# A change to a kernel

A Trainium2 kernel in raw Bass. Each change is traced through the code before it is run; then its result is given, and at the end why.

## The inputs

From the reference program:

~~~python
kernel_name = 'mk_flamingo_gated_d1_seqx_r2_125b37'
~~~

The reference program's inputs, by name, type and shape:

~~~text
x: float32 [2, 2048, 512]
ctx_1024: float32 [2, 128, 512]
mask_Bx1xSxS2_ik0: int32 [2, 1, 2048, 128]
g_xattn: float32 [1]
g_ffn: float32 [1]
L0_xattn_w_q: float32 [512, 512]
L0_xattn_w_k: float32 [512, 512]
L0_xattn_w_v: float32 [512, 512]
L0_xattn_w_o: float32 [512, 512]
L0_ffn_w_gate: float32 [1408, 512]
L0_ffn_w_up: float32 [1408, 512]
L0_ffn_w_down: float32 [512, 1408]
~~~

## The kernel

This version passes the check below. Parts that the changes do not touch are left out, as marked.

~~~python
from contextlib import ExitStack
import concourse.bass as bass
from concourse import mybir
F32 = mybir.dt.float32
F16 = mybir.dt.float16
BF16 = mybir.dt.bfloat16
I32 = mybir.dt.int32
ALU = mybir.AluOpType
ACT = mybir.ActivationFunctionType
AX = mybir.AxisListType.X
P = 128
D = 512
DC = D // P
# ... lines 14 to 27 left out
QSTEPS = 8
def flamingo_layer(nc, x, ctx_in, mask, gates, proj, w_all, out):
    NT = x.shape[0] // P
    NB, KEYS, _ = ctx_in.shape
    TPB = NT // NB
    NU = w_all.shape[0]
    UI = NU // 3
    HID = UI * P
    assert KEYS == P and NU == NT + 1 and TPB % 2 == 0
    def exists(t):
        return not isinstance(t, int) or 0 <= t < NT
    def over_tiles(eng, body):
        for b in range(NB):
            first, end = b * TPB, (b + 1) * TPB
# ... lines 42 to 48 left out
    def batch_before(t, b):
        return b - 1 if isinstance(t, int) and t % TPB == 0 else b
    with ExitStack() as top:
        def sb(name, shape, dt, stack=top):
            return stack.enter_context(nc.sbuf_tensor(name, shape, dt))
        def sem(name):
            return top.enter_context(nc.semaphore(name))
        x1 = sb("x1", [P, NT, D], F32)
        w_hi = sb("w_hi", [P, NU, D], F16)
        w_lo = sb("w_lo", [P, NU, D], F16)
        ident = sb("ident", [P, P], F32)
        gate_raw = sb("gate_raw", [P, 2], F32)
        gate_tanh = sb("gate_tanh", [P, 2], F32)
        gate_mul = sb("gate_mul", [P, 2], F32)
        minus_half = sb("minus_half", [P, 1], F32)
        eps = sb("eps", [P, 1], F32)
        work = sb("work", [P, 4, D], F32)
        xn = sb("xn", [P, 2, D], F32)
# ... lines 67 to 72 stand in the diff
        k_hi, k_lo = (sb(n, [P, DC, NB, KEYS], F16, att) for n in ("k_hi", "k_lo"))
        v_hi, v_lo = (sb(n, [P, NB, D], F16, att) for n in ("v_hi", "v_lo"))
        ident_b = sb("ident_b", [P, P], BF16, att)
        bias = sb("bias", [P, NT, KEYS], BF16, att)
        valid = sb("valid", [P, NT], F32, att)
        ps = top.enter_context(nc.psum_tensor("ps", [P, 8, 512], F32))
        ctx_loaded, mask_loaded, gate_loaded = sem("ctx_loaded"), sem("mask_loaded"), sem("gate_loaded")
        proj_loaded = [sem(f"proj_loaded{m}") for m in range(4)]
        X_PARTS = ((0, 2), (2, TPB), (TPB, NT))
        x_loaded = [sem(f"x_loaded{i}") for i in range(3)]
# ... lines 83 to 85 left out
        zeroed, ident_ready, identb_ready = sem("zeroed"), sem("ident_ready"), sem("identb_ready")
        s_turned, s_hi, s_split = sem("s_turned"), sem("s_hi"), sem("s_split")
        kv_done, kv_hi, kv_split = sem("kv_done"), sem("kv_hi"), sem("kv_split")
        bias_step, gate_step = sem("bias_step"), sem("gate_step")
        with ExitStack() as tmp:
# ... lines 91 to 109 left out
            with nc.Block() as block:
                @block.sync
                def _(sp):
                    sp.dma_start(ctx_raw, ctx_in.rearrange("b p d -> p b d")).then_inc(ctx_loaded, 16)
                    sp.dma_start(gate_raw[:], gates).then_inc(gate_loaded, 16)
                    def load_proj(m):
                        sp.dma_start(raw[:, m * DC:(m + 1) * DC],
                                     proj[m * DC:(m + 1) * DC].rearrange("m p d -> p m d")).then_inc(proj_loaded[m], 16)
# ... lines 118 to 133 left out
                def _(pe):
                    def turn(n):
# ... lines 136 to 139 left out
                        elif n >= NB and (n - NB) % DC == 0:
                            pe.wait_ge(proj_loaded[(n - NB) // DC], 16)
                        if n >= 4:
                            pe.wait_ge(s_split, n - 3)
                        for c in range(DC):
                            last = nc.tensor.transpose(ps[:, n % 4, c * P:(c + 1) * P], src[:, c * P:(c + 1) * P], ident[:])
                        last.then_inc(s_turned, 1)
# ... lines 147 to 149 left out
                    for m in range(DC):
                        s = slice(m * P, (m + 1) * P)
                        terms = [(w[:, c, s], k[:, c, :]) for c in range(DC) for w, k in ((wk_hi, c_hi), (wk_hi, c_lo), (wk_lo, c_hi))]
                        for i, (w, k) in enumerate(terms):
                            last = nc.tensor.matmul(kv[m][0], w, k, start=(i == 0), stop=(i == len(terms) - 1))
                        last.then_inc(kv_done, 1)
                    for b in range(NB):
                        s = slice(b * KEYS, (b + 1) * KEYS)
                        pe.wait_ge(kv_split, b + 1)
                        terms = [(k[:, c, s], w[:, c, :]) for c in range(DC) for k, w in ((c_hi, wv_hi), (c_hi, wv_lo), (c_lo, wv_hi))]
                        for i, (k, w) in enumerate(terms):
                            last = nc.tensor.matmul(kv[DC + b][0], k, w, start=(i == 0), stop=(i == len(terms) - 1))
                        last.then_inc(kv_done, 1)
# ... lines 163 to 165 left out
                def _(act):
                    act.wait_ge(gate_loaded, 16)
                    nc.scalar.activation(gate_tanh[:], gate_raw[:], ACT.Tanh).then_inc(gate_step, 1)
# ... lines 169 to 172 left out
                    def keys_hi(i):
                        act.wait_ge(kv_done, i + 1)
                        nc.scalar.activation(kv[i][1], kv[i][0], ACT.Copy, scale=1.0 / PROJ_SCALE).then_inc(kv_hi, 1)
# ... lines 176 to 182 left out
                def _(dve):
                    def turn_lo(n):
                        dve.wait_ge(s_hi, n + 1)
                        nc.vector.scalar_tensor_tensor(
                            out=turns[n][2], in0=ps[:, n % 4, :].rearrange("p (c n) -> p c n", n=P), scalar=turns[n][3],
                            in1=turns[n][1], op0=ALU.mult, op1=ALU.subtract).then_inc(s_split, 1)
                    def keys_lo(i):
                        dve.wait_ge(kv_hi, i + 1)
                        nc.vector.scalar_tensor_tensor(
                            out=kv[i][2], in0=kv[i][0], scalar=1.0 / PROJ_SCALE, in1=kv[i][1],
                            op0=ALU.mult, op1=ALU.subtract).then_inc(kv_split, 1)
# ... lines 194 to 203 left out
                    nc.vector.tensor_scalar(bias[:], mask_raw, 0.0, NEG, ALU.is_equal, ALU.mult).then_inc(bias_step, 1)
# ... lines 205 to 219 left out
        def inverse_scales(dve, n, bufs, step, base):
            amax, s, s_up, inv = (bufs["small"][:, i, 0:n // BLOCK] for i in range(4))
            dve.wait_ge(step, base + 1)
            nc.vector.tensor_scalar(s_up, amax, SIXTH * DOWN, GUARD * DOWN, ALU.mult, ALU.max).then_inc(step, 1)
            nc.vector.tensor_scalar(s, amax, SIXTH, GUARD, ALU.mult, ALU.max).then_inc(step, 1)
            dve.wait_ge(step, base + 2)
            nc.vector.reciprocal(inv, s_up).then_inc(step, 1)
        def divide(dve, src, bufs, step, count, done):
# ... lines 228 to 232 left out
            nc.vector.tensor_tensor(blocks(v), blocks(src), inv.unsqueeze(2).broadcast_to([P, nb, BLOCK]), ALU.mult).then_inc(done, 1)
# ... lines 234 to 237 left out
        def magic_step(act, n, bufs, divided, count, squared, magic_ready, nth):
            act.wait_ge(divided, count)
            nc.scalar.activation(bufs["sum"][:, 0:n], bufs["v"][:, 0:n], ACT.Square, scale=MAGIC_SQUARE ** 0.5).then_inc(squared, 1)
            act.wait_ge(squared, nth)
            nc.scalar.activation(bufs["magic"][:, 0:n], bufs["sum"][:, 0:n], ACT.Identity, scale=MAGIC,
                                 bias=MAGIC * MAGIC_BASE).then_inc(magic_ready, 1)
# ... lines 244 to 246 left out
        def without_magic(engine, n, bufs, step, count, done):
            engine.wait_ge(step, count)
            engine.tensor_tensor(bufs["v"][:, 0:n], bufs["sum"][:, 0:n], bufs["magic"][:, 0:n], ALU.subtract).then_inc(done, 1)
        def scaled_back(engine, dst, bufs, step, count):
            n = dst.shape[1]
            nb = n // BLOCK
            blocks = lambda a: a.rearrange("p (b k) -> p b k", k=BLOCK)
            v, s = bufs["v"][:, 0:n], bufs["small"][:, 1, 0:nb]
            engine.wait_ge(step, count)
            engine.tensor_tensor(blocks(dst), blocks(v), s.unsqueeze(2).broadcast_to([P, nb, BLOCK]), ALU.mult).then_inc(step, 1)
        def turn_tile(pe, bank, src, n):
            for c in range(n):
                last = nc.tensor.transpose(ps[:, bank, c * P:(c + 1) * P], src[:, c * P:(c + 1) * P], ident[:])
# ... lines 260 to 265 stand in the diff
            nc.vector.bn_stats(f_stats[:, par], x1[:, t, :]).then_inc(f_stats_step, 1)
        def ffn_aggregate(t, par):
            nc.vector.bn_aggr(f_moments[:, par], f_stats[:, par]).then_inc(f_stats_step, 1)
        def ffn_rstd(pool, t, par):
            pool.wait_ge(f_stats_step, 2 * t + 2)
            if not isinstance(t, int) or t >= 2:
# ... lines 272 to 275 left out
        def ffn_normalise(dve, t, par):
            dve.wait_ge(f_rstd_step, 2 * t + 2)
            nc.vector.tensor_scalar(xn[:, par], x1[:, t, :], f_moments[:, par, 0:1], f_rstd[:, par, 1:2],
                                    ALU.subtract, ALU.mult).then_inc(f_xn_ready, 1)
        def ffn_x_scales(dve, t, par):
            dve.wait_ge(f_xn_ready, t + 1)
            scale_steps(dve, xn[:, par], xbufs, fx_step, QSTEPS * t)
        def ffn_x_magic(act, t):
            magic_step(act, D, xbufs, fx_step, QSTEPS * t + 5, fx_squared, fx_magic, t + 1)
        def ffn_x_round(dve, t):
            with_magic(dve, D, xbufs, fx_magic, t + 1, fx_step)
            without_magic(dve, D, xbufs, fx_step, QSTEPS * t + 6, fx_step)
# ... lines 288 to 293 stand in the diff
            wbufs = {n: sb(f"w_{n}", [P, D], F32, tmp) for n in ("v", "sum", "magic")}
            w_small = sb("w_small", [P, 2, 4, D // BLOCK], F32, tmp)
# ... lines 296 to 302 stand in the diff
            inv_den = sb("inv_den", [P, HEADS], F32, tmp)
            prob = work[:].rearrange("p r (c k) -> p r c k", k=KEYS)
            pt_hi, pt_lo = (sb(n, [P, 4, 4, P], F16, tmp) for n in ("pt_hi", "pt_lo"))
            o = sb("o", [P, D], F32, tmp)
            ot_hi, ot_lo = (sb(n, [P, DC, P], F16, tmp) for n in ("ot_hi", "ot_lo"))
            w_loaded = [sem(f"w_loaded{i}") for i in range(2)]
            w_scaled, w_divided, w_raised, w_rounded = sem("w_scaled"), sem("w_divided"), sem("w_raised"), sem("w_rounded")
            w_squared, w_magic, w_turned, w_hi_done, w_split = sem("w_squared"), sem("w_magic"), sem("w_turned"), sem("w_hi_done"), sem("w_split")
            stats_step, rstd_step, xn_ready = sem("stats_step"), sem("rstd_step"), sem("xn_ready")
            x_turned, x_hi_done, x_split = sem("x_turned"), sem("x_hi_done"), sem("x_split")
            q_done, q_hi_done, q_split = sem("q_done"), sem("q_hi_done"), sem("q_split")
            scores_ready, max_ready, exp_done = sem("scores_ready"), sem("max_ready"), sem("exp_done")
            p_turned, p_hi_done, p_split, p_used = sem("p_turned"), sem("p_hi_done"), sem("p_split"), sem("p_used")
            inv_ready, o_ready = sem("inv_ready"), sem("o_ready")
            o_turned, o_hi_done, o_split = sem("o_turned"), sem("o_hi_done"), sem("o_split")
            out_done, x1_done = sem("out_done"), sem("x1_done")
            TURN_X, TURN_W, TURN_O, TURN_P = 0, 1, 2, (3, 4, 5, 6)
            O_BANK, Q_BANK = 6, 7
            def unit_bufs(par):
                return {**wbufs, "small": w_small[:, par]}
            def turn_bank(par, k):
                return 4 + (par + k) % 2
            with nc.Block() as block:
                @block.sync
                def _(sp):
# ... lines 328 to 332 left out
                    with sp.Fori(1, NT // 2) as pair:
                        for par in (0, 1):
                            sp.wait_ge(w_divided, 2 * pair + par - 1)
                            load(2 * pair + par, par)
                    sp.wait_ge(w_divided, NT - 1)
                    load(NT, 0)
                @block.gpsimd
                def _(pool):
                    def rstd_of(t, par, b):
# ... lines 342 to 348 left out
                        nc.gpsimd.tensor_tensor(rstd[:, par, 2:3], rstd[:, par, 1:2], valid[:, bass.ts(t, 1)], ALU.mult).then_inc(rstd_step, 1)
                    def unit_round(u, par):
                        without_magic(pool, D, unit_bufs(par), w_raised, u + 1, w_rounded)
                        if not isinstance(u, int) or u >= 1:
                            pool.wait_ge(w_turned, u)
                        scaled_back(pool, w_f[:], unit_bufs(par), w_rounded, 2 * u + 1)
# ... lines 355 to 362 left out
                    unit_round(NT, 0)
                @block.tensor
                def _(pe):
                    def turn_x(t, bank, par):
                        pe.wait_ge(xn_ready, t + 1)
                        turn_tile(pe, bank, xn[:, par], DC).then_inc(x_turned, 1)
                    def project_q(t):
# ... lines 370 to 376 stand in the diff
                    def score_bias(t, r):
                        if not isinstance(t, int) or t >= 1:
                            pe.wait_ge(exp_done, 4 * (t - 1) + r + 1)
                        nc.tensor.matmul(ps[:, r, :], ident_b[:], bias[:, bass.ts(t, 1), :].broadcast_to([P, 4, KEYS]),
                                         start=True, stop=False, skip_group_check=True)
                    def scores(t, par, b, between):
                        pe.wait_ge(q_split, t + 1)
                        for c in range(DC):
                            between(c)
                            for i, (a, k) in enumerate(((q_hi, k_hi), (q_hi, k_lo), (q_lo, k_hi))):
                                for r in range(4):
                                    s = slice(r * HD, (r + 1) * HD)
                                    last = nc.tensor.matmul(ps[:, r, c * KEYS:(c + 1) * KEYS], a[s, par, c, :], k[s, c, b, :],
                                                            start=False, stop=(c == DC - 1 and i == 2), skip_group_check=True)
                        last.then_inc(scores_ready, 1)
                    def turn_p(t, par, r):
                        pe.wait_ge(exp_done, 4 * t + r + 1)
                        bank = turn_bank(par, TURN_P[r])
# ... lines 395 to 398 left out
                        turn_tile(pe, bank, prob[:, r].rearrange("p c k -> p (c k)"), 4).then_inc(p_turned, 1)
                    def weigh_v(t, b, r):
# ... lines 401 to 403 left out
                        for c in range(4):
                            s = slice((4 * c + r) * HD, (4 * c + r + 1) * HD)
                            for i, (a, v) in enumerate(((pt_hi, v_hi), (pt_hi, v_lo), (pt_lo, v_hi))):
                                last = nc.tensor.matmul(ps[:, O_BANK, s], a[:, r, c, :], v[:, b, s], start=(i == 0), stop=(i == 2))
                        last.then_inc(p_used, 1)
                    def turn_o(t, par_next):
                        pe.wait_ge(o_ready, t + 1)
                        if exists(t + 2):
                            pe.wait_ge(x_split, t + 3)
                        turn_tile(pe, turn_bank(par_next, TURN_O), o, DC).then_inc(o_turned, 1)
                    def project_out(t, half):
                        pe.wait_ge(o_split, t + 1)
                        terms = [(a[:, c, :], w[:, c, :]) for c in range(DC) for a, w in ((ot_hi, wo_hi), (ot_hi, wo_lo), (ot_lo, wo_hi))]
                        n = len(terms) // 2
                        for i in range(half * n, half * n + n):
                            last = nc.tensor.matmul(ps[:, O_BANK, :], *terms[i], start=(i == 0), stop=(i == len(terms) - 1),
                                                    skip_group_check=True)
                        if half == 1:
                            last.then_inc(out_done, 1)
                    def turn_w(u, bank):
                        pe.wait_ge(w_rounded, 2 * u + 2)
                        turn_tile(pe, bank, w_f, DC).then_inc(w_turned, 1)
# ... lines 426 to 462 left out
                    turn_x(0, turn_bank(1, TURN_X), 0)
                    project_q(0)
                    over_tiles(pe, iteration)
                    for r in (2, 3):
                        weigh_v(NT - 1, NB - 1, r)
                    turn_w(NT - 1, turn_bank(0, TURN_W))
# ... lines 469 to 474 stand in the diff
                    def split_hi(src, dst, turned, count, done, scale=1.0):
                        act.wait_ge(turned, count)
                        nc.scalar.activation(dst, src, ACT.Copy, scale=scale).then_inc(done, 1)
                    def turned(bank):
                        return ps[:, bank, :].rearrange("p (c n) -> p c n", n=P)
# ... lines 480 to 486 stand in the diff
                        split_hi(turned(bank), ot_hi[:], o_turned, t + 1, o_hi_done)
                    def weights_hi(u, bank):
                        split_hi(ps[:, bank, :], w_hi[:, u, :], w_turned, u + 1, w_hi_done, W_SCALE)
                    def q_hi_of(t, par):
                        if not isinstance(t, int) or t >= 2:
                            act.wait_ge(scores_ready, t - 1)
                        split_hi(turned(Q_BANK), q_hi[:, par], q_done, t + 1, q_hi_done, Q_SCALE)
                    def exps(t, par, r):
                        act.wait_ge(max_ready, 4 * t + r + 1)
                        if r == 0 and (not isinstance(t, int) or t >= 2):
                            act.wait_ge(inv_ready, t - 1)
                        for c in range(4):
                            h = 4 * c + r
                            last = nc.scalar.activation(prob[:, r, c], ps[:, r, c * KEYS:(c + 1) * KEYS], ACT.Exp,
                                                        bias=neg_max[:, h:h + 1], scale=1.0, accum_out=den[:, par, h:h + 1])
                        last.then_inc(exp_done, 1)
                    def p_hi(t, par, r):
                        if not isinstance(t, int) or t >= 1:
                            act.wait_ge(p_used, 4 * (t - 1) + r + 1)
                        split_hi(turned(turn_bank(par, TURN_P[r])), pt_hi[:, r], p_turned, 4 * t + r + 1, p_hi_done)
                    def iteration(t, par, b):
                        if exists(t + 1):
                            x_hi(t + 1, turn_bank(par, TURN_X))
                        magic_step(act, D, unit_bufs(par), w_divided, t + 1, w_squared, w_magic, t + 1)
# ... lines 511 to 517 left out
                        p_hi(t, par, 1)
                        exps(t, par, 3)
                        if exists(t + 1):
                            q_hi_of(t + 1, 1 - par)
                        p_hi(t, par, 2)
                        p_hi(t, par, 3)
                    nc.scalar.activation(den[:, 0, 0:1], gate_raw[:, 0:1], ACT.Exp)
# ... lines 525 to 534 stand in the diff
                    def split_lo(src, hi, dst, hi_done, count, done, scale=1.0):
                        dve.wait_ge(hi_done, count)
                        nc.vector.scalar_tensor_tensor(out=dst, in0=src, scalar=scale, in1=hi, op0=ALU.mult,
                                                       op1=ALU.subtract).then_inc(done, 1)
# ... lines 539 to 545 stand in the diff
                        split_lo(ps[:, bank, :], w_hi[:, u, :], w_lo[:, u, :], w_hi_done, u + 1, w_split, W_SCALE)
                    def p_lo(t, par, r):
                        split_lo(turned(turn_bank(par, TURN_P[r])), pt_hi[:, r], pt_lo[:, r], p_hi_done, 4 * t + r + 1, p_split)
                    def q_lo_of(t, par):
                        split_lo(turned(Q_BANK), q_hi[:, par], q_lo[:, par], q_hi_done, t + 1, q_split, Q_SCALE)
                    def statistics(t, par):
                        nc.vector.bn_stats(stats[:, par], x1[:, t, :]).then_inc(stats_step, 1)
                    def aggregate(t, par):
                        nc.vector.bn_aggr(moments[:, par], stats[:, par]).then_inc(stats_step, 1)
                    def normalise(t, par):
                        dve.wait_ge(rstd_step, 3 * t + 3)
                        if not isinstance(t, int) or t >= 2:
                            dve.wait_ge(x_turned, t - 1)
                        nc.vector.tensor_scalar(xn[:, par], x1[:, t, :], moments[:, par, 0:1], rstd[:, par, 2:3],
                                                ALU.subtract, ALU.mult).then_inc(xn_ready, 1)
                    def maxima(t, rs):
                        dve.wait_ge(scores_ready, t + 1)
                        for r in rs:
                            dst = neg_max[:].rearrange("p (c r) -> p r c", r=4)[:, r]
                            nc.vector.tensor_reduce(dst, turned(r), AX, ALU.max, negate=True).then_inc(max_ready, 1)
# ... lines 566 to 568 left out
                    def sums(t, par):
# ... lines 570 to 573 left out
                        nc.vector.tensor_tensor(o[:].rearrange("p (h d) -> p h d", d=HD),
                                                ps[:, O_BANK, :].rearrange("p (h d) -> p h d", d=HD),
                                                inv_den[:].unsqueeze(2).broadcast_to([P, HEADS, HD]), ALU.mult).then_inc(o_ready, 1)
                    def residual(t):
                        dve.wait_ge(out_done, t + 1)
                        nc.vector.scalar_tensor_tensor(out=x1[:, t, :], in0=ps[:, O_BANK, :], scalar=gate_mul[:, 0:1],
                                                       in1=x1[:, t, :], op0=ALU.mult, op1=ALU.add).then_inc(x1_done, 1)
# ... lines 581 to 591 left out
                    def round_up(u, par):
                        with_magic(dve, D, unit_bufs(par), w_magic, u + 1, w_raised)
                    def iteration(t, par, b):
# ... lines 595 to 597 left out
                        if exists(t + 1):
                            x_lo(t + 1, turn_bank(par, TURN_X))
# ... lines 600 to 602 left out
                        if exists(t - 1):
                            o_lo(t - 1, turn_bank(par, TURN_O))
                        maxima(t, (3,))
                        round_up(t, par)
                        unit_maxima(t + 1, 1 - par)
                        if isinstance(t, int) and t < 2:
                            dve.wait_ge(x_loaded[1 + t], 16)
# ... lines 610 to 624 stand in the diff
                        p_lo(t, par, 3)
                        unit_divide(t + 1, 1 - par)
                    dve.wait_ge(x_loaded[0], 16)
                    statistics(0, 0)
                    dve.wait_ge(stats_step, 1)
                    aggregate(0, 0)
                    normalise(0, 0)
                    statistics(1, 1)
                    dve.wait_ge(stats_step, 3)
                    x_lo(0, turn_bank(1, TURN_X))
                    aggregate(1, 1)
                    normalise(1, 1)
                    unit_maxima(0, 0)
                    unit_scales(0, 0)
# ... lines 639 to 656 stand in the diff
        HALF = [(0, 6), (6, UI - 6)]
        with ExitStack() as tmp:
# ... lines 659 to 671 stand in the diff
            h_magic = [sem(f"h_magic{i}") for i in range(2)]
# ... lines 673 to 679 stand in the diff
                    def store(t, par, b):
                        sp.wait_ge(result_ready, t + 1)
                        sp.dma_start(out[bass.ts(t, P), :], result[:, par]).then_inc(stored[par], 16)
                    over_tiles(sp, store)
                    for par in (0, 1):
                        sp.wait_ge(stored[par], 16 * (NT // 2))
                @block.gpsimd
                def _(pool):
                    def rstd_of(t, par, b):
                        if not (isinstance(t, int) and t == 0):
                            ffn_rstd(pool, t, par)
# ... lines 691 to 703 stand in the diff
                            s = slice(k * P, (k + 1) * P)
                            for a, w, first in ((xt_hi, w_hi, True), (xt_hi, w_lo, False), (xt_lo, w_hi, False)):
                                for side in (0, 1):
                                    dst = ps[:, 2 * (g % 2) + side, 0:n * P].rearrange("p (u n) -> p u n", n=P)
                                    u = side * UI + u0
                                    last = nc.tensor.matmul(dst, a[:, par, k, :], w[:, u:u + n, s], start=(k == 0 and first),
                                                            stop=(k == DC - 1 and a is xt_lo))
                        last.then_inc(up_done, 1)
                    def turn_h(t, g):
                        u0, n = GROUPS[g]
                        pe.wait_ge(h_step[g // 2], QSTEPS * t + QSTEPS)
# ... lines 715 to 758 stand in the diff
                        if g >= 2 or not isinstance(t, int) or t >= 1:
                            act.wait_ge(h_ready, 4 * t + g - 1)
                        nc.scalar.activation(silu[:, g % 2, 0:n], ps[:, 2 * (g % 2), 0:n], ACT.Silu, scale=1.0 / W_SCALE).then_inc(silu_done, 1)
                    def h_hi(t, g):
                        u0, n = GROUPS[g]
                        act.wait_ge(h_turned, 4 * t + g + 1)
                        if not isinstance(t, int) or t >= 1:
                            act.wait_ge(down_done, t)
                        nc.scalar.activation(ht_hi[:, u0:u0 + n, :], ps[:, 4 + g % 2, 0:n * P].rearrange("p (u n) -> p u n", n=P),
                                             ACT.Copy, scale=H_SCALE).then_inc(h_hi_done, 1)
                    def h_magic_of(t, half):
                        magic_step(act, HALF[half][1] * P, hbufs, h_step[half], QSTEPS * t + 5, h_squared[half], h_magic[half], t + 1)
                    def iteration(t, par, b):
                        silu_of(t, 0)
                        if exists(t - 1):
                            h_hi(t - 1, 0)
                            h_hi(t - 1, 1)
# ... lines 776 to 778 left out
                        if exists(t - 1):
                            h_hi(t - 1, 2)
                            h_hi(t - 1, 3)
                        silu_of(t, 2)
                        if exists(t + 1) and not exists(t - 1):
                            x_hi(t + 1, 1 - par)
                        silu_of(t, 3)
# ... lines 786 to 804 stand in the diff
                        if not isinstance(t, int) or t >= 1:
                            dve.wait_ge(h_step[g // 2], QSTEPS * (t - 1) + 5)
                        nc.vector.scalar_tensor_tensor(
                            out=h[:, u0 * P:(u0 + n) * P], in0=ps[:, 2 * (g % 2) + 1, 0:n * P], scalar=1.0 / W_SCALE,
                            in1=silu[:, g % 2, 0:n * P], op0=ALU.mult, op1=ALU.mult).then_inc(h_ready, 1)
                    def h_lo(t, g):
                        u0, n = GROUPS[g]
                        dve.wait_ge(h_hi_done, 4 * t + g + 1)
                        nc.vector.scalar_tensor_tensor(
                            out=ht_lo[:, u0:u0 + n, :], in0=ps[:, 4 + g % 2, 0:n * P].rearrange("p (u n) -> p u n", n=P),
                            scalar=H_SCALE, in1=ht_hi[:, u0:u0 + n, :], op0=ALU.mult, op1=ALU.subtract).then_inc(h_split, 1)
                    def h_scales(t, half):
                        u0, n = HALF[half]
                        dve.wait_ge(h_ready, 4 * t + 2 * half + 2)
                        scale_steps(dve, h[:, u0 * P:(u0 + n) * P], hbufs, h_step[half], QSTEPS * t)
                    def h_round(t, half):
                        u0, n = HALF[half]
                        with_magic(dve, n * P, hbufs, h_magic[half], t + 1, h_step[half])
                        without_magic(dve, n * P, hbufs, h_step[half], QSTEPS * t + 6, h_step[half])
                        if not isinstance(t, int) or t >= 1:
                            dve.wait_ge(h_turned, 4 * (t - 1) + 2 * half + 2)
                        scaled_back(dve, h_f[:, u0 * P:(u0 + n) * P], hbufs, h_step[half], QSTEPS * t + 7)
                    def residual(t, par):
                        dve.wait_ge(down_done, t + 1)
                        if not isinstance(t, int) or t >= 2:
                            dve.wait_ge(stored[par], 8 * (t - par))
                        nc.vector.scalar_tensor_tensor(out=result[:, par], in0=ps[:, DOWN_BANK + par, :], scalar=gate_mul[:, 1:2],
                                                       in1=x1[:, t, :], op0=ALU.mult, op1=ALU.add).then_inc(result_ready, 1)
                    def iteration(t, par, b):
                        gated(t, 0)
                        if exists(t - 1):
                            h_lo(t - 1, 0)
                            h_lo(t - 1, 1)
                        if exists(t + 1):
                            ffn_x_scales(dve, t + 1, 1 - par)
                        if exists(t + 2):
                            ffn_statistics(t + 2, par)
                            dve.wait_ge(f_stats_step, 2 * t + 5)
                        gated(t, 1)
                        if exists(t + 2):
                            ffn_aggregate(t + 2, par)
                        if exists(t + 1):
                            ffn_x_round(dve, t + 1)
                        if exists(t - 1):
# ... lines 849 to 872 stand in the diff
           L0_ffn_w_gate, L0_ffn_w_up, L0_ffn_w_down):
    import numpy as np
    import concourse.bacc as bacc
    from concourse.bass_utils import run_bass_kernel_spmd as run
    x = np.asarray(x)
    nb, s, d = x.shape
    hid = L0_ffn_w_gate.shape[0]
    down = np.asarray(L0_ffn_w_down).reshape(d // P, P, hid // P, P).transpose(2, 1, 0, 3).reshape(hid // P, P, d)
    arrays = {
# ... lines 882 to 886 left out
        "w_all": np.concatenate([np.asarray(L0_ffn_w_gate).reshape(hid // P, P, d), np.asarray(L0_ffn_w_up).reshape(hid // P, P, d), down]),
# ... lines 888 to 890 left out
    args = [nc.dram_tensor(n, a.shape, mybir.dt.from_np(a.dtype), kind="ExternalInput").ap() for n, a in arrays.items()]
    args.append(nc.dram_tensor("out_dram", (nb * s, d), mybir.dt.float32, kind="ExternalOutput").ap())
# ... lines 893 to 895 left out
~~~

## The check

Each version is built for the chip and then run in the instruction-level simulator with its race detector on. The run must end, and the outputs must be finite and agree with the reference within bounds. A version can fail by a data race, a semaphore race, a deadlock, NaN or inf, wrong values, a read of memory that it has not written, or a refusal by the build. The simulator fills memory that was never written with NaN and refuses most reads of bytes that still belong to an earlier tile.

## Change 1, to the kernel above

~~~diff
--- before.py
+++ after.py
@@ -67,6 +67,7 @@
         f_stats = sb("f_stats", [P, 2, 6], F32)
         f_moments = sb("f_moments", [P, 2, 2], F32)
         f_rstd = sb("f_rstd", [P, 2, 2], F32)
+        xt_hi, xt_lo = (sb(n, [P, 2, DC, P], F16) for n in ("xt_hi", "xt_lo"))
         fx_small = sb("fx_small", [P, 4, D // BLOCK], F32)
         att = top.enter_context(ExitStack())
         wq_hi, wq_lo, wo_hi, wo_lo = (sb(n, [P, DC, D], F16, att) for n in ("wq_hi", "wq_lo", "wo_hi", "wo_lo"))
@@ -260,6 +261,7 @@
             return last
         f_stats_step, f_rstd_step, f_xn_ready = sem("f_stats_step"), sem("f_rstd_step"), sem("f_xn_ready")
         fx_step, fx_squared, fx_magic, fx_turned = (sem(n) for n in ("fx_step", "fx_squared", "fx_magic", "fx_turned"))
+        fx_hi_done, fx_split = sem("fx_hi_done"), sem("fx_split")
         xbufs = {"v": work[:, 0], "sum": work[:, 1], "magic": work[:, 2], "small": fx_small}
         x_f = work[:, 3]
         def ffn_statistics(t, par):
@@ -288,6 +290,17 @@
             if not isinstance(t, int) or t >= 1:
                 dve.wait_ge(fx_turned, t)
             scaled_back(dve, x_f, xbufs, fx_step, QSTEPS * t + 7)
+        def ffn_turn_x(pe, t, bank):
+            pe.wait_ge(fx_step, QSTEPS * t + QSTEPS)
+            turn_tile(pe, bank, x_f, DC).then_inc(fx_turned, 1)
+        def ffn_x_hi(act, t, par, bank):
+            act.wait_ge(fx_turned, t + 1)
+            nc.scalar.activation(xt_hi[:, par], ps[:, bank, :].rearrange("p (c n) -> p c n", n=P), ACT.Copy).then_inc(fx_hi_done, 1)
+        def ffn_x_lo(dve, t, par, bank):
+            dve.wait_ge(fx_hi_done, t + 1)
+            nc.vector.scalar_tensor_tensor(
+                out=xt_lo[:, par], in0=ps[:, bank, :].rearrange("p (c n) -> p c n", n=P), scalar=1.0,
+                in1=xt_hi[:, par], op0=ALU.mult, op1=ALU.subtract).then_inc(fx_split, 1)
         with ExitStack() as tmp:
             w_raw = sb("w_raw", [P, 2, D], F32, tmp)
             w_f = sb("w_f", [P, D], F32, tmp)
@@ -296,7 +309,6 @@
             stats = sb("stats", [P, 2, 6], F32, tmp)
             moments = sb("moments", [P, 2, 2], F32, tmp)
             rstd = sb("rstd", [P, 2, 3], F32, tmp)
-            xt_hi, xt_lo = (sb(n, [P, DC, P], F16, tmp) for n in ("xt_hi", "xt_lo"))
             q_hi, q_lo = (sb(n, [P, 2, DC, P], F16, tmp) for n in ("q_hi", "q_lo"))
             neg_max = sb("neg_max", [P, HEADS], F32, tmp)
             den = sb("den", [P, 2, HEADS], F32, tmp)
@@ -370,7 +382,7 @@
                         pe.wait_ge(x_split, t + 1)
                         for m in range(DC):
                             s = slice(m * P, (m + 1) * P)
-                            terms = [(w[:, c, s], a[:, c, :]) for c in range(DC) for w, a in ((wq_hi, xt_hi), (wq_hi, xt_lo), (wq_lo, xt_hi))]
+                            terms = [(w[:, c, s], a[:, 1, c, :]) for c in range(DC) for w, a in ((wq_hi, xt_hi), (wq_hi, xt_lo), (wq_lo, xt_hi))]
                             for i, (w, a) in enumerate(terms):
                                 last = nc.tensor.matmul(ps[:, Q_BANK, s], w, a, start=(i == 0), stop=(i == len(terms) - 1))
                         last.then_inc(q_done, 1)
@@ -469,6 +481,7 @@
                     turn_o(NT - 1, 0)
                     for half in (0, 1):
                         project_out(NT - 1, half)
+                    ffn_turn_x(pe, 0, Q_BANK)
                     turn_w(NT, turn_bank(0, TURN_O))
                 @block.scalar
                 def _(act):
@@ -480,7 +493,7 @@
                     def x_hi(t, bank):
                         if not isinstance(t, int) or t >= 1:
                             act.wait_ge(q_done, t)
-                        split_hi(turned(bank), xt_hi[:], x_turned, t + 1, x_hi_done)
+                        split_hi(turned(bank), xt_hi[:, 1], x_turned, t + 1, x_hi_done)
                     def o_hi(t, bank):
                         if not isinstance(t, int) or t >= 1:
                             act.wait_ge(out_done, t)
@@ -525,10 +538,11 @@
                     x_hi(0, turn_bank(1, TURN_X))
                     q_hi_of(0, 0)
                     over_tiles(act, iteration)
+                    magic_step(act, D, unit_bufs(0), w_divided, NT + 1, w_squared, w_magic, NT + 1)
                     weights_hi(NT - 1, turn_bank(0, TURN_W))
                     o_hi(NT - 1, turn_bank(0, TURN_O))
-                    magic_step(act, D, unit_bufs(0), w_divided, NT + 1, w_squared, w_magic, NT + 1)
                     ffn_x_magic(act, 0)
+                    ffn_x_hi(act, 0, 0, Q_BANK)
                     weights_hi(NT, turn_bank(0, TURN_O))
                 @block.vector
                 def _(dve):
@@ -539,7 +553,7 @@
                     def turned(bank):
                         return ps[:, bank, :].rearrange("p (c n) -> p c n", n=P)
                     def x_lo(t, bank):
-                        split_lo(turned(bank), xt_hi[:], xt_lo[:], x_hi_done, t + 1, x_split)
+                        split_lo(turned(bank), xt_hi[:, 1], xt_lo[:, 1], x_hi_done, t + 1, x_split)
                     def o_lo(t, bank):
                         split_lo(turned(bank), ot_hi[:], ot_lo[:], o_hi_done, t + 1, o_split)
                     def weights_lo(u, bank):
@@ -610,15 +624,22 @@
                         if exists(t + 2):
                             statistics(t + 2, par)
                             dve.wait_ge(stats_step, 2 * t + 5)
+                        elif not exists(t + 1):
+                            ffn_statistics(0, 0)
+                            dve.wait_ge(f_stats_step, 1)
                         p_lo(t, par, 0)
                         if exists(t + 2):
                             aggregate(t + 2, par)
+                        elif not exists(t + 1):
+                            ffn_aggregate(0, 0)
                         unit_scales(t + 1, 1 - par)
                         p_lo(t, par, 1)
                         if exists(t - 1):
                             residual(t - 1)
                         if exists(t + 2):
                             normalise(t + 2, par)
+                        elif not exists(t + 1):
+                            ffn_normalise(dve, 0, 0)
                         if exists(t + 1):
                             q_lo_of(t + 1, 1 - par)
                         p_lo(t, par, 2)
@@ -639,18 +660,15 @@
                     unit_divide(0, 0)
                     q_lo_of(0, 0)
                     over_tiles(dve, iteration)
-                    ffn_statistics(0, 0)
                     denominators(NT - 1, (NT - 1) % 2)
                     sums(NT - 1, (NT - 1) % 2)
-                    dve.wait_ge(f_stats_step, 1)
-                    ffn_aggregate(0, 0)
                     weights_lo(NT - 1, turn_bank(0, TURN_W))
+                    ffn_x_scales(dve, 0, 0)
                     o_lo(NT - 1, turn_bank(0, TURN_O))
                     round_up(NT, 0)
-                    ffn_normalise(dve, 0, 0)
-                    ffn_x_scales(dve, 0, 0)
+                    ffn_x_round(dve, 0)
                     residual(NT - 1)
-                    ffn_x_round(dve, 0)
+                    ffn_x_lo(dve, 0, 0, Q_BANK)
                     weights_lo(NT, turn_bank(0, TURN_O))
         att.close()
         GROUPS = [(0, 3), (3, 3), (6, 3), (9, UI - 9)]
@@ -659,13 +677,11 @@
             HN = HALF[0][1] * P
             hbufs = {n: sb(f"h_{n}", [P, HN], F32, tmp) for n in ("v", "sum", "magic")}
             hbufs["small"] = sb("h_small", [P, 4, HN // BLOCK], F32, tmp)
-            xt_hi, xt_lo = (sb(n, [P, 2, DC, P], F16, tmp) for n in ("fxt_hi", "fxt_lo"))
             silu = sb("silu", [P, 2, 3 * P], F32, tmp)
             h = sb("h", [P, HID], F32, tmp)
             h_f = sb("h_f", [P, HID], F32, tmp)
             ht_hi, ht_lo = (sb(n, [P, UI, P], F16, tmp) for n in ("ht_hi", "ht_lo"))
             result = sb("result", [P, 2, D], F32, tmp)
-            x_hi_done, x_split = sem("fx_hi_done"), sem("fx_split")
             up_done, silu_done, h_ready = sem("up_done"), sem("silu_done"), sem("h_ready")
             h_step = [sem(f"h_step{i}") for i in range(2)]
             h_squared = [sem(f"h_squared{i}") for i in range(2)]
@@ -673,7 +689,7 @@
             h_turned, h_hi_done, h_split = sem("h_turned"), sem("h_hi_done"), sem("h_split")
             down_done, result_ready = sem("down_done"), sem("result_ready")
             stored = [sem(f"stored{i}") for i in range(2)]
-            DOWN_BANK = 6
+            X_BANK, DOWN_BANK = 4, 6
             with nc.Block() as block:
                 @block.sync
                 def _(sp):
@@ -691,13 +707,10 @@
                     over_tiles(pool, rstd_of)
                 @block.tensor
                 def _(pe):
-                    def turn_x(t):
-                        pe.wait_ge(fx_step, QSTEPS * t + QSTEPS)
-                        turn_tile(pe, 4, x_f, DC).then_inc(fx_turned, 1)
                     def gate_up(t, par, g):
                         u0, n = GROUPS[g]
                         if g == 0:
-                            pe.wait_ge(x_split, t + 1)
+                            pe.wait_ge(fx_split, t + 1)
                         if g >= 2 or not isinstance(t, int) or t >= 1:
                             pe.wait_ge(h_ready, 4 * t + g - 1)
                         for k in range(DC):
@@ -715,44 +728,47 @@
                         if g >= 2:
                             pe.wait_ge(h_split, 4 * t + g - 1)
                         elif g == 0 and exists(t + 1):
-                            pe.wait_ge(x_split, t + 2)
+                            pe.wait_ge(fx_split, t + 2)
                         elif g == 1 and (not isinstance(t, int) or t >= 1):
                             pe.wait_ge(h_split, 4 * t)
                         turn_tile(pe, 4 + g % 2, h_f[:, u0 * P:(u0 + n) * P], n).then_inc(h_turned, 1)
-                    def down(t, par):
-                        pe.wait_ge(h_split, 4 * t + 4)
+                    def down(t, par, halves=(0, 1)):
                         if not isinstance(t, int) or t >= 2:
                             pe.wait_ge(result_ready, t - 1)
-                        terms = [(a[:, j, :], w[:, 2 * UI + j, :]) for j in range(UI)
-                                 for a, w in ((ht_hi, w_hi), (ht_hi, w_lo), (ht_lo, w_hi))]
-                        for i, (a, w) in enumerate(terms):
-                            last = nc.tensor.matmul(ps[:, DOWN_BANK + par, :], a, w, start=(i == 0), stop=(i == len(terms) - 1))
-                        last.then_inc(down_done, 1)
+                        for half in halves:
+                            pe.wait_ge(h_split, 4 * t + 2 * half + 2)
+                            u0, n = HALF[half]
+                            for j in range(u0, u0 + n):
+                                for i, (a, w) in enumerate(((ht_hi, w_hi), (ht_hi, w_lo), (ht_lo, w_hi))):
+                                    last = nc.tensor.matmul(ps[:, DOWN_BANK + par, :], a[:, j, :], w[:, 2 * UI + j, :], start=(j == 0 and i == 0),
+                                                            stop=(j == UI - 1 and i == 2), skip_group_check=True)
+                        if 1 in halves:
+                            last.then_inc(down_done, 1)
                     def iteration(t, par, b):
                         for g in range(4):
                             if g == 3 and not exists(t - 1):
-                                turn_x(t + 1)
+                                ffn_turn_x(pe, t + 1, X_BANK)
                             gate_up(t, par, g)
-                            if g < 2 and exists(t - 1):
-                                turn_h(t - 1, 2 * g)
-                                turn_h(t - 1, 2 * g + 1)
+                            half = {0: 0, 2 if isinstance(t, int) and t == 1 else 1: 1}.get(g)
+                            if half is not None and exists(t - 1):
+                                turn_h(t - 1, 2 * half)
+                                turn_h(t - 1, 2 * half + 1)
                         if exists(t + 1) and exists(t - 1):
                             pe.wait_ge(h_split, 4 * (t - 1) + 3)
-                            turn_x(t + 1)
+                            ffn_turn_x(pe, t + 1, X_BANK)
                         if exists(t - 1):
                             down(t - 1, 1 - par)
-                    turn_x(0)
                     over_tiles(pe, iteration)
-                    for g in range(4):
-                        turn_h(NT - 1, g)
-                    down(NT - 1, (NT - 1) % 2)
+                    for half in (0, 1):
+                        turn_h(NT - 1, 2 * half)
+                        turn_h(NT - 1, 2 * half + 1)
+                        down(NT - 1, (NT - 1) % 2, (half,))
                 @block.scalar
                 def _(act):
                     def x_hi(t, par):
-                        act.wait_ge(fx_turned, t + 1)
                         if not isinstance(t, int) or t >= 2:
                             act.wait_ge(up_done, 4 * (t - 2) + 4)
-                        nc.scalar.activation(xt_hi[:, par], ps[:, 4, :].rearrange("p (c n) -> p c n", n=P), ACT.Copy).then_inc(x_hi_done, 1)
+                        ffn_x_hi(act, t, par, X_BANK)
                     def silu_of(t, g):
                         n = GROUPS[g][1] * P
                         act.wait_ge(up_done, 4 * t + g + 1)
@@ -786,19 +802,16 @@
                         if exists(t + 1) and exists(t - 1):
                             x_hi(t + 1, 1 - par)
                         h_magic_of(t, 0)
+                        if not exists(t + 1):
+                            h_hi(t, 0)
+                            h_hi(t, 1)
                         h_magic_of(t, 1)
                     nc.scalar.activation(silu[:, 0, 0:1], gate_raw[:, 0:1], ACT.Silu)
-                    x_hi(0, 0)
                     over_tiles(act, iteration)
-                    for g in range(4):
+                    for g in (2, 3):
                         h_hi(NT - 1, g)
                 @block.vector
                 def _(dve):
-                    def x_lo(t, par):
-                        dve.wait_ge(x_hi_done, t + 1)
-                        nc.vector.scalar_tensor_tensor(
-                            out=xt_lo[:, par], in0=ps[:, 4, :].rearrange("p (c n) -> p c n", n=P), scalar=1.0,
-                            in1=xt_hi[:, par], op0=ALU.mult, op1=ALU.subtract).then_inc(x_split, 1)
                     def gated(t, g):
                         u0, n = GROUPS[g]
                         dve.wait_ge(silu_done, 4 * t + g + 1)
@@ -849,24 +862,28 @@
                             h_lo(t - 1, 2)
                             h_lo(t - 1, 3)
                         gated(t, 2)
+                        if not exists(t - 1):
+                            ffn_x_lo(dve, t + 1, 1 - par, X_BANK)
                         h_scales(t, 0)
-                        if exists(t + 1):
-                            x_lo(t + 1, 1 - par)
+                        if exists(t + 1) and exists(t - 1):
+                            ffn_x_lo(dve, t + 1, 1 - par, X_BANK)
                         gated(t, 3)
                         h_round(t, 0)
                         h_scales(t, 1)
                         if exists(t + 2):
                             ffn_normalise(dve, t + 2, par)
+                        if not exists(t + 1):
+                            h_lo(t, 0)
+                            h_lo(t, 1)
                         h_round(t, 1)
                         if exists(t - 1):
                             residual(t - 1, 1 - par)
-                    x_lo(0, 0)
                     ffn_statistics(1, 1)
                     dve.wait_ge(f_stats_step, 3)
                     ffn_aggregate(1, 1)
                     ffn_normalise(dve, 1, 1)
                     over_tiles(dve, iteration)
-                    for g in range(4):
+                    for g in (2, 3):
                         h_lo(NT - 1, g)
                     residual(NT - 1, (NT - 1) % 2)
 def kernel(x, ctx_1024, mask_Bx1xSxS2_ik0, g_xattn, g_ffn, L0_xattn_w_q, L0_xattn_w_k, L0_xattn_w_v, L0_xattn_w_o,
~~~

### Trace

1. Diff, hunk by hunk.
 - `xt_hi, xt_lo` go to the top stack as [P,2,DC,P] F16. `fx_hi_done, fx_split` go to the top. Helpers `ffn_turn_x`, `ffn_x_hi`, `ffn_x_lo` take a bank.
 - The attention phase drops its own [P,DC,P] pair and uses slot 1 in `project_q`, `x_hi`, `x_lo`.
 - PE tail adds `ffn_turn_x(pe, 0, Q_BANK)` (bank 7). ACT tail moves `magic_step(... NT + 1)` first and adds `ffn_x_hi(act, 0, 0, Q_BANK)`.
 - The last DVE iteration takes `ffn_statistics`, `ffn_aggregate` and `ffn_normalise` of tile 0. DVE tail is reordered.
 - FFN phase: the local pair and its semaphores go. `turn_x(0)`, `x_hi(0, 0)`, `x_lo(0, 0)` are dropped.
 - `down` is split by halves, and the second `turn_h` pair moves at t=1. The last tile's `h_hi`/`h_lo` 0 and 1 move into its iteration. `ffn_x_lo` comes earlier at t=0.

2. Sizes. `GROUPS` ends in `UI-9`, `NU == NT + 1` and NT is even, so UI is odd: UI=11, NU=33, NT=32. `HALF` is (0,6),(6,5).

3. Space: does the attention phase grow too far? The pair was 2048 B and is now 4096 B, so growth is 2048 B per partition. In bytes:
 - x1 65536, w 67584, ident 512, small ones about 300, work 8192, xn 4096, xt 4096. BLOCK is not printed; with 16, `fx_small` is 512. Top is about 150.8 KB.
 - att: 16384 + 4096·NB + 256 + 8192 + 128.
 - tmp: 4096+2048+6144+1024+about 130+4096+256+8192+2048+2048 = about 30080.
 - With NB=2 the sum is near 214000, and it was near 212000 before. With NB=4 it is near 222200, and it was near 220200.
 The Trainium skill's SBUF page gives 224 KiB (229376) active and about 208 KiB (212992) once the descriptor scratch is taken. The entry that feeds `ctx_in` and the construction of `nc` are left out. With NB=4 the passing version already lies above 212992, so the scratch would have to be smaller and 2 KiB more fits. With NB=2 and the full scratch it would overflow by about 1 KB. This stays an open risk.

4. Last attention iteration, t=31 (par 1). `elif not exists(t + 1)` is true for int 31 only; at 30, `exists(31)` holds. `ffn_statistics(0, 0)` reads x1[:,0], written by `residual(0)` some thirty iterations back, with handshakes through `o_ready` and `out_done` since. `f_stats_step` goes to 1, is waited for, then goes to 2, and the Pool's rstd waits for `2 * t + 2` = 2.

5. Does `ffn_normalise(dve, 0, 0)`, waiting for `f_rstd_step` 2, block? The Pool tail line is left out, but it stands before `unit_round(NT, 0)`. What can precede it is `unit_round(31)`, needing `w_raised` 32 (`round_up(t, par)`, earlier in this DVE iteration) and `w_turned` 31. That turn of unit 30 has slot TURN_W=1, before the O and P turns, so it does not depend on the later `p_lo(t, par, 2)`. No cycle is seen.

6. xn[:,0] is rewritten there. Its last PE reader is `turn_x(30)`. DVE passed `x_lo(31)` in iteration 30, which waits for `x_hi_done` 32, and ACT raised that after `x_turned` 32. The overwrite is ordered.

7. `ffn_x_scales(dve, 0, 0)` writes work[:,0], which is also prob row 0. In its last iteration DVE passed `p_lo(31, 3)`, waiting for `p_hi_done` 128. ACT raised that after `p_turned` 128, so all four probability rows were read. The same chain covers work[:,1..3].

8. ACT `magic_step` for unit 32, moved ahead: is `sum`/`magic` still being read? It waits for `w_divided` 33, from `unit_divide(32)` at the end of DVE iteration 31. That routine's body is left out, but it overwrites `v`, and every steady iteration likewise places `magic_step` on `w_divided` alone before the weight split. Nothing upstream of it needs `weights_hi(31)`.

9. Tail walked as a schedule.
 - DVE: denominators, sums (`o_ready` 32), `weights_lo(31)`, scales (`fx_step` 5), `o_lo`, `round_up(32)`, x_round (`fx_step` 8), residual, `ffn_x_lo`, `weights_lo(32)`.
 - ACT: magic 32, `weights_hi(31)`, `o_hi`, `ffn_x_magic`, `ffn_x_hi`, `weights_hi(32)`.
 - PE: turn_w(31) bank 5, turn_o bank 4, project_out, ffn_turn_x bank 7, turn_w(32) bank 4.
 `ffn_x_magic` needs 5, already given before `o_lo`. `ffn_turn_x` needs 8, given after fx_magic. `residual` needs `out_done` 32, issued before `ffn_turn_x`. `ffn_x_lo` needs `fx_hi_done` 1. Every wait points to earlier work.

10. Bank 7 in that tail: the last user was Q of tile 31. `scores` waited for `q_split` 32, which follows both the ACT and DVE reads. Bank 4 for turn_w(32): PE passed `o_split` 32 in `project_out`. PSUM guarding by bank, as the Trainium skill's PSUM page asks, is met.

11. xt slots. Tile 0 of the FFN goes to slot 0, while attention reads slot 1 only. FFN tile 1 writes slot 1 in the next Block. `gate_up(0)` waits for `fx_split` 1, given by the attention tail's `ffn_x_lo`. Removed increments: the counts of `fx_turned`, `fx_hi_done` and `fx_split` stand at 1 on entry, and tile 1 makes them 2.

12. FFN t=0. PE issues gate_up 0,1,2, then `ffn_turn_x(1)` waits for `fx_step` 16, given by `ffn_x_round(1)` before `gated(0,2)`. ACT does x_hi(1) between silu 2 and 3. DVE now does `ffn_x_lo(1)` after `gated(0,2)`, waiting for `fx_hi_done` 2. None of this needs silu 3 or the later `h_scales`.

13. t=1. The dict is {0:0, 2:1}. gate_up g=2 needs `h_ready` 5, from `gated(1,0)`. Then turn_h(0,2) needs h_split 1 and turn_h(0,3) needs 2, both from DVE's early `h_lo` calls. ACT's `h_hi(0,2)` waits on that turn; gate_up g=2 waited on nothing behind it. At t=2 and t=16 the dict is {0:0, 1:1}, the former order. X_BANK 4 is refilled after `h_split` 4(t-1)+3, and turn_h(t,0) waits for `fx_split` t+2.

14. Last tile, 31. ACT `h_hi(31,0)` waits for `h_turned` 125 and `down_done` 31. PE gives both: `down(30)` in its iteration (h_split 124), then turn_h(31,0), needing `h_step[0]` 256 from `h_round(31,0)`. DVE did that before `h_lo(31,0)`. ACT's `h_magic_of(31,1)` comes after h_hi 0 and 1, and DVE's `h_round(31,1)` after h_lo 0 and 1. `h_scales(31,1)` precedes both, so the needed 253 is there. No cycle.

15. `down(31)` in halves: half 0 waits for h_split 126 and covers j=0..5 with start at j=0. turn_h(31,2) and (31,3) use banks 4 and 5, with h_split 125 and 126. Half 1 covers j=6..10 and stops at j=10. The accumulator is bank 7, which the transposes do not touch, so their clearing of written bits does not reach it. Only half 1 increments `down_done`, so it reaches 32. The tails keep groups 2,3: h_hi and h_lo are each done four times for tile 31.

16. Weighing. No ordering or value fault is found. The riskiest new access is the DVE write of work[:,0] before the output projection, closed by `p_lo(t, par, 3)` through `p_hi_done` 128. The remaining doubt is the 2 KiB of SBUF growth, whose limit depends on unprinted lines. The forecast is a pass, with a refusal by the build for space as the main alternative.

Verdict before the run: it passes the check (chance of passing: 77 in 100).

### Result

The version was refused by the build.

~~~text
AssertionError: ran out of SBUF while allocating tensor ot_hi (dt.float16[128, 4, 128]); need 1024B, have 832B (base=228512, top=229344)
  line 910, in kernel: flamingo_layer(nc, *args)
  line 319, in flamingo_layer: ot_hi, ot_lo = (sb(n, [P, DC, P], F16, tmp) for n in ("ot_hi", "ot_lo"))
  line 319, in <genexpr>: ot_hi, ot_lo = (sb(n, [P, DC, P], F16, tmp) for n in ("ot_hi", "ot_lo"))
  line 53, in sb: return stack.enter_context(nc.sbuf_tensor(name, shape, dt))
~~~

## Trying a fix

The message stops at `ot_hi`: base 228512, top 229344, so 832 B remain for 1024 B, and `ot_lo` needs another 1024 B. The phase is short by 1216 B. Moving `xt_hi, xt_lo` to the top stack as `[P, 2, DC, P]` turned 2048 B into 4096 B there; without that growth `ot_hi` starts at 226464 and both fit, with 832 B left. Step 3 named the growth but left the limit open. A repair must recover 1216 B while keeping slot 0 for FFN tile 0. Attention uses slot 1 only, and slot 0 stays idle until `ffn_x_hi(act, 0, 0, Q_BANK)`, after the last `project_out`. The `ot` pair has exactly one slot's shape and dtype, so it can live in slot 0, which recovers 2048 B.

~~~diff
--- before.py
+++ after.py
@@ -317,5 +317,5 @@
             pt_hi, pt_lo = (sb(n, [P, 4, 4, P], F16, tmp) for n in ("pt_hi", "pt_lo"))
             o = sb("o", [P, D], F32, tmp)
-            ot_hi, ot_lo = (sb(n, [P, DC, P], F16, tmp) for n in ("ot_hi", "ot_lo"))
+            ot_hi, ot_lo = xt_hi[:, 0], xt_lo[:, 0]
             w_loaded = [sem(f"w_loaded{i}") for i in range(2)]
             w_scaled, w_divided, w_raised, w_rounded = sem("w_scaled"), sem("w_divided"), sem("w_raised"), sem("w_rounded")
@@ -498,5 +498,5 @@
                         if not isinstance(t, int) or t >= 1:
                             act.wait_ge(out_done, t)
-                        split_hi(turned(bank), ot_hi[:], o_turned, t + 1, o_hi_done)
+                        split_hi(turned(bank), ot_hi, o_turned, t + 1, o_hi_done)
                     def weights_hi(u, bank):
                         split_hi(ps[:, bank, :], w_hi[:, u, :], w_turned, u + 1, w_hi_done, W_SCALE)
@@ -556,5 +556,5 @@
                         split_lo(turned(bank), xt_hi[:, 1], xt_lo[:, 1], x_hi_done, t + 1, x_split)
                     def o_lo(t, bank):
-                        split_lo(turned(bank), ot_hi[:], ot_lo[:], o_hi_done, t + 1, o_split)
+                        split_lo(turned(bank), ot_hi, ot_lo, o_hi_done, t + 1, o_split)
                     def weights_lo(u, bank):
                         split_lo(ps[:, bank, :], w_hi[:, u, :], w_lo[:, u, :], w_hi_done, u + 1, w_split, W_SCALE)
~~~

The attention phase should now end at 228512, below 229344. The new risk is the reuse of slot 0. `ffn_x_hi` waits for `fx_turned` 1, whose transposes follow both halves of `project_out(NT - 1)` on PE, and PE had waited for `o_split` NT. `ffn_x_lo` follows `fx_hi_done` 1 and the residual's `out_done` wait. No semaphore count changes. A fault hidden in the moved tail or in left-out lines remains possible, but a pass is likely. Chance of passing: 86 in 100.

The patched version failed with a data race.

~~~text
RaceCondition: Single-core race (core 0)
WRITE(silu) without proper synchronization with prior op WRITE(silu) which is Activation instruction #865, but this WRITE is only synchronized with Activation instructions through #864.
Prior Instruction I-6192 : ACT Activation out=[dt.float32@silu_set:[[768, 128], [1, 1]]] in=[dt.float32@gate_raw_set:[[2, 128], [1, 1]], 0, 1, 0] func=ActivationFunctionType.Silu 
Current Instruction I-6194 : ACT Activation wait:S[up_done]>=1 out=[dt.float32@silu_set:[[768, 128], [1, 384]]] in=[dt.float32@ps_set:[[4096, 128], [1, 384]], 0, 0.00390625, 0] func=ActivationFunctionType.Silu  update:S[silu_done]++1
~~~

### A second try, on top of the first

The run shows the first fault gone: `ot_hi` and `ot_lo` were placed, and a race that the refusal hid now shows. I-6192 is the warm-up `nc.scalar.activation(silu[:, 0, 0:1], gate_raw[:, 0:1], ACT.Silu)`, which increments nothing. I-6194, which waits for `up_done` 1 and writes 384 columns of `silu`, is `silu_of(0, 0)`. Before the change, `x_hi(0, 0)` stood between them, and its increment led through `x_lo(0, 0)`, `gate_up(0, 0)` and `up_done` back to ACT, so it ordered the warm-up too. Dropping `x_hi(0, 0)` removed that chain, because `fx_split` 1 now comes from the attention phase. The repair supplies an increment on the warm-up itself and a wait before `silu_of`. The other printed warm-up, on `den`, is still followed by `x_hi(0, ...)`.

~~~diff
--- before.py
+++ after.py
@@ -684,4 +684,5 @@
             result = sb("result", [P, 2, D], F32, tmp)
             up_done, silu_done, h_ready = sem("up_done"), sem("silu_done"), sem("h_ready")
+            silu_warm = sem("silu_warm")
             h_step = [sem(f"h_step{i}") for i in range(2)]
             h_squared = [sem(f"h_squared{i}") for i in range(2)]
@@ -807,5 +808,6 @@
                             h_hi(t, 1)
                         h_magic_of(t, 1)
-                    nc.scalar.activation(silu[:, 0, 0:1], gate_raw[:, 0:1], ACT.Silu)
+                    nc.scalar.activation(silu[:, 0, 0:1], gate_raw[:, 0:1], ACT.Silu).then_inc(silu_warm, 1)
+                    act.wait_ge(silu_warm, 1)
                     over_tiles(act, iteration)
                     for g in (2, 3):
~~~

ACT now waits for the completion of its own warm-up before any `silu_of`, so both slots of `silu` are written after it. The wait depends on nothing else and cannot deadlock. One semaphore is added. The halves of `down`, the moved `turn_h` pair and the last tile's early `h_hi` and `h_lo` have not been shown to run to the end, but their recounted waits close, so a pass is likely. Chance of passing: 86 in 100.

The patched version passed the check.

The pass confirms both cures: the `ot` pair fits in slot 0, and the warm-up is ordered before the writes of `silu`; the patched version was not run on a chip. The order of the change is kept. What is given up is a slot of its own for FFN tile 0 during the last output projection, and ACT now waits once for its warm-up. The first patch did not pass alone: it got past the build and then met the race. The second was run only on top of the first. Its increment need not have been the warm-up's own: one on a later activation on ACT ahead of `silu_of(0, 0)`, waited for before it, orders the warm-up too, as `x_hi(0, 0)` did.

## Why change 1 failed

The deciding rule comes from the builder: all allocations live together must end no higher than its top. Before the change, the attention phase held one slot per name, and the two-slot pair was allocated only after `att.close()`, so the two sizes never added up in one phase.

The second rule is the race detector's: off TensorE, two writes to the same bytes need a chain of increments and waits between them, on one engine too, where an explicit drain also serves. The warm-up had borrowed that chain from the FFN phase's `x_hi(0, 0)`, whose increment followed it on ACT.

On a chip. The build refuses this version, so no program exists and nothing reaches a chip.

The trace in hindsight. Step 3 worked out the failure and did not follow it: "With NB=2 and the full scratch it would overflow by about 1 KB." It then kept NB=4 with a smaller scratch as an equal case, and step 16 called the growth "the remaining doubt" and forecast a pass.

The printed code, taken with a 16 KiB scratch, points to NB=2. `X_PARTS = ((0, 2), (2, TPB), (TPB, NT))` has an empty third part if NB is 1. At NB=4 the sum before the change, about 220200, already exceeds the 212992 B that the Trainium skill's SBUF page leaves after the scratch, yet that kernel built. The inference that at NB=4 "2 KiB more fits" had no support either, since a smaller scratch says nothing of how much room is left. The reported top, 229344, is 224 KiB less 32 B, with the scratch likely counted inside the base: the step's sum near 214000 plus 16384 comes within about 200 B of the 230560 at which the phase would have ended. The sum was left rounded where the margin called for bytes.

Step 16's "No ordering or value fault is found" is also wrong. Step 1 listed the dropped `x_hi(0, 0)`, and step 11 followed the counts of its semaphore, but neither asked which earlier ACT instruction its increment had ordered. Step 12 walked the first FFN tile for deadlock only and left out the warm-up, whose write to `silu` is printed in the diff just above the dropped call.

To carry over. When a change moves buffers from a phase-local stack to one that stays open, add up in bytes each phase in which they now live, and use the fact that the earlier version built to rule out unprinted shapes. A buffer freed in a later phase does not pay for growth in an earlier one. When a change drops an instruction with an increment, look also at what stood before it on that engine: instructions without an increment of their own may have been ordered by it.
